# A change to a kernel

A Trainium2 kernel in Tile for eight cores. Each change is traced through the code before it is run; then its result is given, and at the end why.

## The reference

~~~python
import numpy as np
import jax
import jax.numpy as jnp
def _softmax(x, axis=-1):
    return jax.nn.softmax(x, axis=axis)
def _gelu(x):
    return jax.nn.gelu(x, approximate=True)
def _silu(x):
    return jax.nn.silu(x)
def _sigmoid(x):
    return jax.nn.sigmoid(x)
def _layernorm(x, axis=-1, eps=1e-05):
    m = jnp.mean(x, axis=axis, keepdims=True)
    v = jnp.var(x, axis=axis, keepdims=True)
    return (x - m) / jnp.sqrt(v + eps)
def _scatter_add(tgt, idx, src, axis=0):
    return tgt.at[idx].add(src)
def _segment_sum(src, seg, n):
    return jax.ops.segment_sum(src, seg, n)
kernel_name = 'mk_rec_standalone_d1_rec_r8_d2cd60'
def setup_float32(seed: int=0):
    np.random.seed(seed)
    _w = jnp.asarray
    def _rec_inputs():
        import jax
        import jax.numpy as jnp
        _rk = jax.random.key(0)
        r_inputs = -7.10856e-05 + 0.999911 * jax.random.normal(jax.random.fold_in(_rk, 1), (2048, 128, 128), jnp.float32)
        return r_inputs
    r_inputs = _rec_inputs()
    def _L0_rec_setup():
        import jax, jax.numpy as jnp
        import numpy as np
        BS, F, E = (512, 128, 128)
        A, NH = (128, 2)
        key = jax.random.key(0)
        ks = jax.random.split(key, 12)
        s = 0.02
        return {'inputs': jax.random.normal(ks[0], (BS, F, E), dtype=jnp.float32), 'unary_w': jax.random.normal(ks[1], (NH, E), dtype=jnp.float32) * s, 'unary_b': jax.random.normal(ks[2], (NH,), dtype=jnp.float32) * s, 'wq_w': jax.random.normal(ks[3], (A, E), dtype=jnp.float32) * s, 'wq_b': jax.random.normal(ks[4], (A,), dtype=jnp.float32) * s, 'wk_w': jax.random.normal(ks[5], (A, E), dtype=jnp.float32) * s, 'wk_b': jax.random.normal(ks[6], (A,), dtype=jnp.float32) * s, 'wv_w': jax.random.normal(ks[7], (A, E), dtype=jnp.float32) * s, 'wv_b': jax.random.normal(ks[8], (A,), dtype=jnp.float32) * s, 'res_w': jax.random.normal(ks[9], (E, E), dtype=jnp.float32) * s, 'res_b': jax.random.normal(ks[10], (E,), dtype=jnp.float32) * s}
    _L0_rec_all = _L0_rec_setup()
    _L0_rec_in = {k: v for k, v in _L0_rec_all.items() if k in ('unary_w', 'unary_b', 'wq_w', 'wq_b', 'wk_w', 'wk_b', 'wv_w', 'wv_b', 'res_w', 'res_b')}
    del _L0_rec_all
    return {'r_inputs': r_inputs, 'L0_rec_unary_w': _L0_rec_in['unary_w'], 'L0_rec_unary_b': _L0_rec_in['unary_b'], 'L0_rec_wq_w': _L0_rec_in['wq_w'], 'L0_rec_wq_b': _L0_rec_in['wq_b'], 'L0_rec_wk_w': _L0_rec_in['wk_w'], 'L0_rec_wk_b': _L0_rec_in['wk_b'], 'L0_rec_wv_w': _L0_rec_in['wv_w'], 'L0_rec_wv_b': _L0_rec_in['wv_b'], 'L0_rec_res_w': _L0_rec_in['res_w'], 'L0_rec_res_b': _L0_rec_in['res_b']}
def reference_float32(r_inputs, L0_rec_unary_w, L0_rec_unary_b, L0_rec_wq_w, L0_rec_wq_b, L0_rec_wk_w, L0_rec_wk_b, L0_rec_wv_w, L0_rec_wv_b, L0_rec_res_w, L0_rec_res_b):
    import jax
    import jax.numpy as jnp
    def _L0_rec_ref(inputs, unary_w, unary_b, wq_w, wq_b, wk_w, wk_b, wv_w, wv_b, res_w, res_b):
        import jax, jax.numpy as jnp
        import numpy as np
        BS, F, E = (512, 128, 128)
        A, NH = (128, 2)
        bs = inputs.shape[0]
        n_head = unary_w.shape[0]
        attn_dim = wq_w.shape[0]
        dph = attn_dim // n_head
        unary = inputs @ unary_w.T + unary_b
        unary_weight = jax.nn.softmax(unary, axis=1).reshape(bs * n_head, -1, 1)
        query = (inputs @ wq_w.T + wq_b).reshape(bs * n_head, -1, dph)
        key = (inputs @ wk_w.T + wk_b).reshape(bs * n_head, -1, dph)
        value = (inputs @ wv_w.T + wv_b).reshape(bs * n_head, -1, dph)
        mu_query = query - query.mean(axis=1, keepdims=True)
        mu_key = key - key.mean(axis=1, keepdims=True)
        pair_weight = jnp.einsum('bnd,bmd->bnm', mu_query, mu_key) / jnp.sqrt(jnp.asarray(dph, dtype=inputs.dtype))
        pair_weight = jax.nn.softmax(pair_weight, axis=2)
        attn = unary_weight + pair_weight
        output = (attn @ value).reshape(bs, -1, attn_dim)
        output = output + inputs @ res_w.T + res_b
        return output
    y = _L0_rec_ref(r_inputs, L0_rec_unary_w, L0_rec_unary_b, L0_rec_wq_w, L0_rec_wq_b, L0_rec_wk_w, L0_rec_wk_b, L0_rec_wv_w, L0_rec_wv_b, L0_rec_res_w, L0_rec_res_b)
    return y
_drawn_inputs = setup_float32
def setup_float32(seed=0):
    import zlib
    import numpy as np
    out = dict(_drawn_inputs(seed))
    spreads = {}
    factors = {'L0_rec_unary_b': 200.0,
     'L0_rec_wq_w': 8.0,
     'L0_rec_wq_b': 8.0,
     'L0_rec_wk_w': 8.0,
     'L0_rec_wk_b': 8.0}
    for name, (base, spread) in spreads.items():
        noise = np.random.default_rng([zlib.crc32(name.encode()), seed]).standard_normal(out[name].shape)
        drawn = base * np.exp(spread * noise) if base else spread * noise
        out[name] = jnp.asarray(drawn.astype(out[name].dtype))
    for name, factor in factors.items():
        out[name] = (out[name] * factor).astype(out[name].dtype)
    return out
def setup_inputs():
    return {k: jnp.asarray(v).astype(jnp.bfloat16) for k, v in setup_float32(0).items()}
def reference(**inputs):
    out = reference_float32(**{k: v.astype(jnp.float32) for k, v in inputs.items()})
    return jax.tree.map(lambda v: v.astype(jnp.bfloat16), out)
~~~

## The kernel

This version passes the check below.

~~~python
from concourse import bass, mybir
from concourse.libnrt import logical_to_physical_core_id, PhysicalAddress
from concourse.kernels.custom_comms.operand import get_peer_info
BF = mybir.dt.bfloat16
F32 = mybir.dt.float32
AF = mybir.ActivationFunctionType
ALU = mybir.AluOpType
AX = mybir.AxisListType
NB = 6
CH = 1024
LEAD = 2
NG = 34
NG4 = 33
NG0 = 256 - 3 * NG - 4 * NG4
NGR = (NG0, NG, NG, NG, NG4, NG4, NG4, NG4)
CHUNKS = (NG // 2, NG - 2, NG)
FX = 8
LO, HI = 1e-25, 1e25
XB = 16
def input_shard_spec():
    return {}
def _pa(arm, rank):
    base = arm.logical - arm.logical % 8
    return PhysicalAddress.from_phys(
        logical_to_physical_core_id(base + rank, arm.node_id_4, trn_type="TRN2"), node_id=arm.node_id_4)
def kernel(tc, ins, outs):
    nc = tc.nc
    PE, DV, AC, PO = nc.tensor, nc.vector, nc.scalar, nc.gpsimd
    out = outs[0]
    x = ins["r_inputs"]
    outv = out[:, :, :].rearrange("(g h) f e -> g (h f e)", h=8)
    xg = x[:, :, :].rearrange("(g h) f e -> g (h f e)", h=8)
    pid = nc.sync.partition_id()
    is0 = (pid == 0)
    not0 = (pid > 0)
    far = (pid > 3)
    near = not0 * (pid < 4)
    base = nc.s_assert_within(not0 * (pid * NG - (NG - NG0)) - far * ((pid - 4) * (NG - NG4)), 0, 256 - NG,
                              skip_runtime_bounds_check_because="pid is in range(8)")
    from contextlib import ExitStack
    with ExitStack() as es:
        P1 = es.enter_context(tc.sbuf_pool(name="const", bufs=1))
        TP = es.enter_context(tc.sbuf_pool(name="tp", bufs=6))
        WP = es.enter_context(tc.sbuf_pool(name="wp", bufs=2))
        FP = es.enter_context(tc.sbuf_pool(name="fp", bufs=1))
        MP = es.enter_context(tc.sbuf_pool(name="mp", bufs=3))
        SP = es.enter_context(tc.sbuf_pool(name="sp", bufs=4))
        PQ = es.enter_context(tc.psum_pool(name="pq", bufs=2))
        PS = es.enter_context(tc.psum_pool(name="pst", bufs=2))
        PV = es.enter_context(tc.psum_pool(name="pv", bufs=1))
        PM = es.enter_context(tc.psum_pool(name="pm", bufs=2))
        xt_in = {}
        xring = [P1.tile([128, 4, 256], BF, name=f"x{k}") for k in range(XB)]
        def load_x(g):
            t = xt_in[g] = xring[g % XB]
            src = xg[bass.ds(base + g, 1)].flatten().rearrange("(c p f) -> p c f", p=128, f=256)
            if g == 0:
                for k in range(2):
                    nc.sync.dma_start(out=t[:, 2 * k:2 * k + 2], in_=src[:, 2 * k:2 * k + 2])
            else:
                nc.sync.dma_start(out=t[:], in_=src, **({} if g < NG0 else {"cond": not0 if g < NG4 else near}))
        es.enter_context(tc.manual_schedule(engines={mybir.EngineType.PE, mybir.EngineType.DVE, mybir.EngineType.Activation,
                                                     mybir.EngineType.SP}))
        load_x(0)
        wraw = P1.tile([128, 4, 128], BF, name="wraw")
        bq2 = P1.tile([2, 2, 64], BF, name="bq2")
        bk2 = P1.tile([2, 2, 64], BF, name="bk2")
        bv2 = P1.tile([2, 64], BF, name="bv2")
        rb2 = P1.tile([2, 64], BF, name="rb2")
        uw = P1.tile([2, 128], BF, name="uw")
        wnames = ("L0_rec_wq_w", "L0_rec_wk_w", "L0_rec_wv_w", "L0_rec_res_w")
        for i in range(2):
            nc.scalar.dma_start(out=wraw[:, i, :], in_=ins[wnames[i]][:, :])
        for t, n in ((bq2, "L0_rec_wq_b"), (bk2, "L0_rec_wk_b")):
            nc.sync.dma_start(out=t[:], in_=ins[n][:].rearrange("(j o d) -> j o d", j=2, o=1).to_broadcast([2, 2, 64]))
        zero = P1.tile([128, 512], BF, name="zero")
        DV.memset(zero[:], 0.0)
        warm = P1.tile([1, 1], F32, name="warm")
        DV.memset(warm[:], 0.0)
        AC.activation(warm[:], warm[:], AF.Exp)
        for i in range(2, 4):
            nc.scalar.dma_start(out=wraw[:, i, :], in_=ins[wnames[i]][:, :])
        nc.scalar.dma_start(out=uw[:], in_=ins["L0_rec_unary_w"][:, :])
        for t, n in ((bv2, "L0_rec_wv_b"), (rb2, "L0_rec_res_b")):
            nc.scalar.dma_start(out=t[:], in_=ins[n][:].rearrange("(j d) -> j d", j=2))
        for g in range(1, XB):
            load_x(g)
        idb = P1.tile([128, 128], BF, name="idb")
        PO.memset(idb[:], 0.0)
        PO.affine_select(out=idb[:], in_=idb[:], compare_op=ALU.not_equal, fill=1.0, base=0,
                         pattern=[[-1, 128]], channel_multiplier=1)
        idf = P1.tile([128, 128], F32, name="idf")
        PO.memset(idf[:], 0.0)
        PO.affine_select(out=idf[:], in_=idf[:], compare_op=ALU.not_equal, fill=1.0, base=0,
                         pattern=[[-1, 128]], channel_multiplier=1)
        hm = P1.tile([128, 4], BF, name="hm")
        DV.memset(hm[:], 0.0)
        for c in range(4):
            DV.memset(hm[32 * c:32 * c + 32, c:c + 1], 1.0 / 64)
        jsum = P1.tile([2, 4, 32], BF, name="jsum")
        DV.memset(jsum[:], 64.0)
        DV.memset(jsum[:, :, 24:32], 0.0)
        rsel = P1.tile([2, 4, 32], BF, name="rsel")
        DV.memset(rsel[:], 0.0)
        wu = P1.tile([128, 8, 32], BF, name="wu")
        DV.memset(wu[:], 0.0)
        c2 = P1.tile([2, 2], BF, name="c2")
        DV.tensor_scalar(out=c2[:], in0=idf[0:2, 0:2], scalar1=-0.5, scalar2=None, op0=ALU.add)
        lsel = P1.tile([2, 128], BF, name="lsel")
        DV.tensor_copy(lsel[:].rearrange("p (l m) -> p l m", l=2), idf[0:2, 0:2].unsqueeze(2).to_broadcast([2, 2, 64]))
        DV.tensor_scalar(out=rsel[:, :, 24:26], in0=idf[0:2, 0:2].unsqueeze(1).to_broadcast([2, 4, 2]), scalar1=128.0,
                         scalar2=None, op0=ALU.mult)
        mpj = P1.tile([128, 4, 2], F32, name="mpj")
        DV.tensor_reduce(out=mpj[:], in_=idf[:].rearrange("p (a k j) -> p a j k", a=4, j=2), axis=AX.X, op=ALU.add)
        m16 = P1.tile([128, 16], F32, name="m16")
        DV.tensor_reduce(out=m16[:], in_=idf[:].rearrange("p (a k j) -> p k a j", a=4, j=2), axis=AX.XY, op=ALU.add)
        mask = P1.tile([128, 3, 2, 2, 64], BF, name="mask")
        m12 = P1.tile([128, 3, 2, 2], F32, name="m12")
        DV.tensor_tensor(out=m12[:].rearrange("p g s h -> p (g s h)"), in0=m16[:, 0:12],
                         in1=m16[:, 12:13].to_broadcast([128, 12]), op=ALU.add)
        for g4 in range(3):
            PO.tensor_copy(mask[:, g4], m12[:, g4].unsqueeze(3).to_broadcast([128, 2, 2, 64]))
        wT = P1.tile([128, 4, 128], BF, name="wT")
        wqT = [wT[:, 0, 0:64], wT[:, 0, 64:128]]
        wkT = [wT[:, 1, 0:64], wT[:, 1, 64:128]]
        wvT = [wT[:, 2, 0:64], wT[:, 2, 64:128]]
        wrT = wT[:, 3, :]
        wqa = P1.tile([128, 64], BF, name="wqa")
        wvs = P1.tile([128, 64], BF, name="wvs")
        bqc = P1.tile([128, 2], F32, name="bqc")
        bk = P1.tile([128, 2], F32, name="bk")
        bv = P1.tile([128, 64], F32, name="bv")
        bvs = P1.tile([128, 64], F32, name="bvs")
        uT = P1.tile([128, 2], BF, name="uT")
        def weights(i0):
            pw = PQ.tile([128, 512], F32, name="pq")
            pwb = pw[:].bitcast(BF)
            for i in range(2):
                PE.transpose(pwb[:, i * 128:(i + 1) * 128], wraw[:, i0 + i, :], idb[:])
            DV.tensor_copy(wT[:, i0:i0 + 2].rearrange("p a b -> p (a b)"), pwb[:, 0:256])
        def prep_qk():
            weights(0)
            t64 = SP.tile([128, 64], F32, name="t64")
            DV.tensor_tensor(out=t64[:], in0=wqT[0], in1=wqT[1], op=ALU.add)
            DV.tensor_scalar(out=wqa[:], in0=t64[:], scalar1=0.5, scalar2=None, op0=ALU.mult)
        def prep_bias():
            pb = PQ.tile([128, 512], F32, name="pq")
            PE.matmul(pb[:, 0:2], lhsT=bq2[:].rearrange("p h d -> p (h d)"), rhs=c2[:], start=True, stop=True)
            PE.matmul(pb[:, 2:4], lhsT=bk2[:].rearrange("p h d -> p (h d)"), rhs=idb[0:2, 0:2], start=True, stop=True)
            DV.tensor_copy(bqc[:], pb[:, 0:2])
            DV.tensor_copy(bk[:], pb[:, 2:4])
        def prep_v():
            weights(2)
            pu = PM.tile([128, 512], F32, name="pm")
            pub = pu[:].bitcast(BF)
            PE.transpose(pub[:, 0:2], uw[:], idb[0:2, 0:2])
            DV.tensor_copy(uT[:], pub[:, 0:2])
            for s in range(8):
                PO.tensor_copy(wu[:, s, 4 * s:4 * s + 4].rearrange("p (h j) -> p h j", h=2),
                               uT[:].unsqueeze(1).to_broadcast([128, 2, 2]))
            pb = PQ.tile([128, 512], F32, name="pq")
            PE.matmul(pb[:, 64:128], lhsT=lsel[:], rhs=bv2[:], start=True, stop=True)
            PE.matmul(pb[:, 128:192], lhsT=jsum[:].rearrange("p a b -> p (a b)"), rhs=bv2[:], start=True, stop=False)
            PE.matmul(pb[:, 128:192], lhsT=rsel[:].rearrange("p a b -> p (a b)"), rhs=rb2[:], start=False, stop=True)
            DV.tensor_copy(bv[:], pb[:, 64:128])
            DV.tensor_copy(bvs[:], pb[:, 128:192])
            t64 = SP.tile([128, 64], F32, name="t64")
            DV.tensor_tensor(out=t64[:], in0=wvT[0], in1=wvT[1], op=ALU.add)
            DV.tensor_scalar(out=wvs[:], in0=t64[:], scalar1=64.0, scalar2=None, op0=ALU.mult)
        um2 = P1.tile([128, 2, 128], BF, name="um2")
        wz2 = P1.tile([128, 2, 64], BF, name="wz2")
        onec = P1.tile([128, 1], BF, name="onec")
        DV.memset(onec[:], 1.0)
        vts = []
        for k in range(3):
            v = P1.tile([128, 16, 65], BF, name=f"v{k}")
            PO.memset(v[:, :, 64:65], 1.0)
            vts.append(v)
        slots = [P1.tile([128, 7, CH + FX], BF, name=f"slot{i}") for i in range(NB)]
        fslot = slots[(NG - 1) % NB]
        PO.memset(fslot[:, :, CH:], 1.0)
        rv = P1.tile([128, NG, 2, 8], F32, name="rv")
        last = P1.tile([128, CH + FX], BF, name="last")
        DV.memset(last[:, CH:], 1.0)
        cc = es.enter_context(tc.collective(replica_groups=[list(range(8))], shared_outs=[s[:] for s in slots], sems=2 * NB + 1))
        arr, creds, junk = cc.sems[:NB], cc.sems[NB:2 * NB], cc.sems[2 * NB]
        mines = {}
        def exchange(r):
            mine, slot, w = mines.pop(r), slots[r % NB], (CH if r < NG - 1 else CH + FX)
            for arm in tc.SwitchCoreId([mybir.EngineType.Pool], n=128):
                rank = arm.logical % 8
                if rank:
                    pi = get_peer_info(arm.pa, _pa(arm, 0))
                    if r >= NB:
                        cc.wait_inc(creds[r % NB], 1, block_collective=True)
                    w0 = 0 if r < NGR[rank] else CH
                    cc.remote_dma(slot[:, rank - 1, w0:w], mine[:, w0:w], remote_sem=arr[r % NB], pid=pi.peer_pid,
                                  routing_id=pi.peer_routing_id, dma_engine_mask=pi.peer_dma_mask)
                else:
                    if r == 0:
                        cc.wait_entry_barrier(synchronizes=[slot[:]])
                    n, c = 0, r + LEAD
                    for q in range(1, 8):
                        s = _pa(arm, q)
                        n += bin(get_peer_info(s, arm.pa).peer_dma_mask).count("1")
                        if NB <= c < NG:
                            pi = get_peer_info(arm.pa, s)
                            m = pi.peer_dma_mask & -pi.peer_dma_mask
                            cc.remote_sem_update(creds[c % NB], pid=pi.peer_pid, routing_id=pi.peer_routing_id,
                                                 dma_engine_mask=m, release=[slots[c % NB][:]] if q == 1 else [],
                                                 local_sem=junk)
                    if r == NG - 1:
                        cc.wait_inc(junk, 7 * (NG - NB), block_collective=True)
                    cc.wait_inc(arr[r % NB], n, acquire=[slot[:]])
            for q in range(8):
                if r >= NGR[q]:
                    continue
                src = mine[:, 0:CH] if q == 0 else slot[:, q - 1, 0:CH]
                dst = outv[sum(NGR[:q]) + r].rearrange("(c p f) -> p c f", p=128, f=256)
                nc.sync.dma_start(out=dst, in_=src.rearrange("p (c f) -> p c f", f=256), cond=is0)
        def redo():
            xp = x[:, :, :].flatten().rearrange("(c p r e) -> c p r e", p=128, r=2, e=128)
            op = out[:, :, :].flatten().rearrange("(c p f) -> c p f", p=128, f=256)
            DV.memset(um2[:], 0.0)
            DV.memset(wz2[:], 0.0)
            with tc.For_i(0, 1024) as it:
                xi = FP.tile([128, 2, 128], BF, name="xi")
                nc.sync.dma_start(out=xi[:], in_=xp[bass.ds(it, 1)].rearrange("c p r e -> p (c r) e"))
                pt = pm()
                ptb = pt[:].bitcast(BF)
                for r in range(2):
                    PE.transpose(ptb[:, r * 128:(r + 1) * 128], xi[:, r, :], idb[:])
                xt = FP.tile([128, 256], BF, name="fxt")
                DV.tensor_copy(xt[:].rearrange("p (c r) -> p r c", r=2), ptb[:, 0:256].rearrange("p (r c) -> p r c", r=2))
                px = pm()
                for r in range(2):
                    PE.matmul(px[:, 0:4], lhsT=xi[:, r, :], rhs=hm[:], start=(r == 0), stop=(r == 1))
                xb = FP.tile([128, 16, 2], BF, name="fxb")
                DV.memset(xb[:], 0.0)
                DV.tensor_copy(xb[:, 0:4], px[:, 0:4].unsqueeze(2).to_broadcast([128, 4, 2]))
                pqb = pm()
                for h in range(2):
                    PE.matmul(pqb[64 * h:64 * h + 64, 0:2], lhsT=wqa[:], rhs=xb[:, h:4:2, 0], start=True, stop=True)
                qb = FP.tile([128, 2, 2], F32, name="fqb")
                DV.tensor_tensor(out=qb[:], in0=pqb[:, 0:2].unsqueeze(1).to_broadcast([128, 2, 2]),
                                 in1=bqc[:].unsqueeze(2).to_broadcast([128, 2, 2]), op=ALU.subtract)
                xh = xt[:].rearrange("p (s h f) -> p s h f", s=2, h=2)
                q = FP.tile([128, 2, 2, 64], BF, name="fq")
                k = FP.tile([128, 2, 2, 64], BF, name="fk")
                for j in range(2):
                    for w, dst in ((wqT, q), (wkT, k)):
                        pq = PQ.tile([128, 512], F32, name="pq")
                        for h in range(2):
                            PE.matmul(pq[64 * h:64 * h + 64, 0:128].rearrange("p (s f) -> p s f", s=2), lhsT=w[j],
                                      rhs=xh[:, :, h], start=True, stop=True)
                        pq3 = pq[:, 0:128].rearrange("p (s f) -> p s f", s=2)
                        if dst is q:
                            DV.tensor_tensor(out=q[:, :, j], in0=pq3, in1=qb[:, j].unsqueeze(2).to_broadcast([128, 2, 64]),
                                             op=ALU.subtract)
                        else:
                            AC.activation(k[:, :, j], pq3, AF.Identity, bias=bk[:, j:j + 1])
                pq = PQ.tile([128, 512], F32, name="pq")
                for c in range(4):
                    for l in range(2):
                        PE.matmul(pq[64 * l:64 * l + 64, c * 64:c * 64 + 64], lhsT=xh[:, c // 2, c % 2], rhs=wvT[l],
                                  start=True, stop=True)
                v = vts[0]
                DV.tensor_tensor(out=v[:, 0:4, 0:64], in0=pq[:, 0:256].rearrange("p (a b) -> p a b", b=64),
                                 in1=bv[:].unsqueeze(1).to_broadcast([128, 4, 64]), op=ALU.add)
                e = FP.tile([128, 2, 2, 128], BF, name="fe")
                nb = FP.tile([128, 2, 2], F32, name="fnb")
                pr = FP.tile([128, 2, 2, 128], BF, name="fp")
                for h in range(2):
                    ps = PS.tile([128, 512], F32, name="ps")
                    for s_ in range(2):
                        PE.matmul(ps[:, s_ * 128:(s_ + 1) * 128],
                                  lhsT=q[64 * h:64 * h + 64, s_].rearrange("p j f -> p (j f)"),
                                  rhs=k[64 * h:64 * h + 64, s_].rearrange("p l f -> p (l f)"), start=True, stop=True)
                    DV.tensor_reduce(out=nb[:, h], in_=ps[:, 0:256].rearrange("p (s m) -> p s m", s=2), axis=AX.X,
                                     op=ALU.max)
                    DV.tensor_scalar(out=nb[:, h], in0=nb[:, h], scalar1=-0.125, scalar2=None, op0=ALU.mult)
                    for s_ in range(2):
                        AC.activation(pr[:, h, s_], ps[:, s_ * 128:(s_ + 1) * 128], AF.Exp, scale=0.125, bias=nb[:, h, s_:s_ + 1])
                    pe = pm()
                    peb = pe[:].bitcast(BF)
                    for s_ in range(2):
                        PE.transpose(peb[:, s_ * 128:(s_ + 1) * 128], pr[:, h, s_], idb[:])
                    DV.tensor_copy(e[:, h].rearrange("p s n -> p (s n)"), peb[:, 0:256])
                pv = PV.tile([128, 2, 512], F32, name="pv")
                for r in range(2):
                    for j in range(2):
                        for c in range(4):
                            n0, o = j * 64 + r, (r * 2 + j) * 65
                            PE.matmul(pv[32 * c:32 * c + 32, 0, o:o + 65], lhsT=e[:, c % 2, c // 2, n0:n0 + 64 - r:2],
                                      rhs=v[:, c, :], start=True, stop=True, tile_position=(0, 32 * c))
                o4 = pv[:, 0, 0:260].rearrange("p (a b) -> p a b", b=65)
                ri = FP.tile([128, 4], F32, name="fri")
                DV.reciprocal(ri[:], o4[:, :, 64])
                tmp = FP.tile([128, 4, 64], F32, name="ftmp")
                DV.tensor_tensor(out=tmp[:], in0=o4[:, :, 0:64], in1=ri[:].unsqueeze(2).to_broadcast([128, 4, 64]),
                                 op=ALU.mult)
                pz = PQ.tile([128, 512], F32, name="pq")
                for s_ in range(2):
                    PE.matmul(pz[0:32, 0:128], lhsT=wu[:, s_, :], rhs=xt[:, s_ * 128:(s_ + 1) * 128], start=(s_ == 0),
                              stop=(s_ == 1))
                nm = FP.tile([32, 1], F32, name="fnm")
                DV.tensor_reduce(out=nm[:], in_=pz[0:32, 0:128], axis=AX.X, op=ALU.max, negate=True)
                ue = FP.tile([32, 128], BF, name="fue")
                us = FP.tile([32, 1], F32, name="fus")
                AC.activation(ue[:], pz[0:32, 0:128], AF.Exp, bias=nm[:], accum_out=us[:])
                ui = FP.tile([32, 1], F32, name="fui")
                DV.reciprocal(ui[:], us[:])
                DV.tensor_tensor(out=um2[0:32], in0=mask[0:32, 0].rearrange("p s h f -> p s (h f)"),
                                 in1=ue[:].unsqueeze(1).to_broadcast([32, 2, 128]), op=ALU.mult)
                pvs = pm()
                PE.matmul(pvs[0:32, 0:64], lhsT=xb[:].rearrange("p a b -> p (a b)"), rhs=wvs[:], start=True, stop=True)
                w0 = FP.tile([32, 64], F32, name="fw0")
                DV.tensor_tensor(out=w0[:], in0=pvs[0:32, 0:64], in1=bvs[0:32], op=ALU.add)
                DV.tensor_scalar(out=w0[:], in0=w0[:], scalar1=ui[:], scalar2=None, op0=ALU.mult)
                DV.tensor_tensor(out=wz2[0:32], in0=w0[:].unsqueeze(1).to_broadcast([32, 2, 64]),
                                 in1=mpj[0:32, 0].unsqueeze(2).to_broadcast([32, 2, 64]), op=ALU.mult)
                po = pm()
                for r in range(2):
                    o = po[:, r * 128:(r + 1) * 128]
                    PE.matmul(o, lhsT=um2[:].rearrange("p s a -> p (s a)")[:, r::2], rhs=wz2[:].rearrange("p j d -> p (j d)"),
                              start=True, stop=False)
                    PE.matmul(o, lhsT=xt[:, r:256:2], rhs=wrT, start=False, stop=True)
                ot = FP.tile([128, 256], BF, name="fot")
                DV.tensor_tensor(out=ot[:], in0=po[:, 0:256], in1=tmp[:].rearrange("p a b -> p (a b)"), op=ALU.add)
                nc.sync.dma_start(out=op[bass.ds(it, 1)].rearrange("c p f -> p (c f)"), in_=ot[:], cond=is0)
        S = {}
        def batch(g):
            return (0, 0) if g == 0 else ((g - 1) // 3 + 1, (g - 1) % 3)
        def groups(b):
            return [0] if b == 0 else [g for g in range(3 * b - 2, 3 * b + 1) if g < NG]
        def pm():
            return PM.tile([128, 512], F32, name="pm")
        def st_T(g, split=False):
            xin = xt_in[g]
            d = S.setdefault(g, {})
            pt = PM.tile([128, 512], F32, name="pm")
            ptb = pt[:].bitcast(BF)
            for r in range(2):
                for p in range(4):
                    PE.transpose(ptb[:, p * 256 + r * 128:p * 256 + (r + 1) * 128], xin[:, p, r * 128:(r + 1) * 128], idb[:])
            xt = TP.tile([128, 1024], BF, name="xt")
            xo, xp = xt[:].rearrange("p (a c r) -> p a r c", a=4, r=2), ptb.rearrange("p (a r c) -> p a r c", a=4, r=2)
            if split:
                DV.tensor_copy(xo[:, 0:2], xp[:, 0:2])
                AC.copy(xo[:, 2:4], xp[:, 2:4])
            else:
                AC.copy(xo, xp)
            d["xt"] = xt
        def st_xb(g, small):
            d = S.setdefault(g, {})
            xin = xt_in[g]
            px = small[:, 0:16]
            for p in range(4):
                for r in range(2):
                    PE.matmul(px[:, 4 * p:4 * p + 4], lhsT=xin[:, p, r * 128:(r + 1) * 128], rhs=hm[:],
                              start=(r == 0), stop=(r == 1))
            b, k = batch(g)
            if k == 0:
                S["xb", b] = TP.tile([128, 4, 4, 4, 2], BF, name="xb", bufs=3)
                DV.memset(S["xb", b][:, :, len(groups(b)):], 0.0)
            xb = S["xb", b]
            AC.copy(xb[:, :, k], px.rearrange("p (a c) -> p a c", a=4).unsqueeze(3).to_broadcast([128, 4, 4, 2]))
            d["xb"] = xb
            if g + XB < NG:
                load_x(g + XB)
        def st_qb(g, small):
            d = S[g]
            pqb = small[:, 0:8]
            for h in range(2):
                PE.matmul(pqb[64 * h:64 * h + 64].rearrange("p (a s) -> p a s", a=4), lhsT=wqa[:],
                          rhs=d["xb"][:, :, batch(g)[1], h::2, 0], start=True, stop=True)
            qb = SP.tile([128, 2, 8], F32, name="qb", bufs=5)
            DV.tensor_tensor(out=qb[:], in0=pqb.unsqueeze(1).to_broadcast([128, 2, 8]),
                             in1=bqc[:].unsqueeze(2).to_broadcast([128, 2, 8]), op=ALU.subtract)
            d["qb"] = qb
        def xhead(d, h):
            return d["xt"][:].rearrange("p (s h f) -> p s h f", h=2, f=64)[:, :, h, :]
        def st_Q(g, j, pool=None):
            d = S[g]
            if j == 0:
                d["q"] = WP.tile([128, 8, 2, 64], BF, name="q")
            pq = PQ.tile([128, 512], F32, name="pq") if pool is None else pool.tile([128, 512], F32, name="ps")
            for h in range(2):
                PE.matmul(pq[64 * h:64 * h + 64, :].rearrange("p (a b) -> p a b", b=64), lhsT=wqT[j], rhs=xhead(d, h),
                          start=True, stop=True)
            DV.tensor_tensor(out=d["q"][:, :, j], in0=pq[:].rearrange("p (s f) -> p s f", s=8),
                             in1=d["qb"][:, j, :].unsqueeze(2).to_broadcast([128, 8, 64]), op=ALU.subtract)
        def st_K(g, l, pool=None):
            d = S[g]
            if l == 0:
                d["k"] = WP.tile([128, 8, 2, 64], BF, name="k")
            pq = PQ.tile([128, 512], F32, name="pq") if pool is None else pool.tile([128, 512], F32, name="ps")
            for h in range(2):
                PE.matmul(pq[64 * h:64 * h + 64, :].rearrange("p (a b) -> p a b", b=64), lhsT=wkT[l], rhs=xhead(d, h),
                          start=True, stop=True)
            AC.activation(d["k"][:, :, l], pq[:].rearrange("p (s f) -> p s f", s=8), AF.Identity, bias=bk[:, l:l + 1])
        def st_V(g, qd):
            d = S[g]
            v = d["v"] = vts[g % 3]
            xt4 = d["xt"][:].rearrange("p (s h f) -> p s h f", s=8, h=2)
            pq = PQ.tile([128, 512], F32, name="pq")
            for s in range(4):
                for h in range(2):
                    c = (s * 2 + h) * 64
                    for l in range(2):
                        PE.matmul(pq[64 * l:64 * l + 64, c:c + 64], lhsT=xt4[:, qd * 4 + s, h], rhs=wvT[l],
                                  start=True, stop=True)
            DV.tensor_tensor(out=v[:, qd * 8:qd * 8 + 8, 0:64], in0=pq[:].rearrange("p (a b) -> p a b", b=64),
                             in1=bv[:].unsqueeze(1).to_broadcast([128, 8, 64]), op=ALU.add)
        def st_E(g, qd):
            d = S[g]
            if qd == 0:
                d["e"] = WP.tile([128, 2, 8, 128], BF, name="e")
            pst = [PS.tile([128, 512], F32, name="ps") for _ in range(2)]
            for s in range(4):
                sm = qd * 4 + s
                for h in range(2):
                    PE.matmul(pst[h][:, s * 128:(s + 1) * 128],
                              lhsT=d["k"][64 * h:64 * h + 64, sm].rearrange("p l f -> p (l f)"),
                              rhs=d["q"][64 * h:64 * h + 64, sm].rearrange("p l f -> p (l f)"),
                              start=True, stop=True)
            for h in range(2):
                AC.activation(d["e"][:, h, qd * 4:qd * 4 + 4, :].rearrange("p s n -> p (s n)"), pst[h][:], AF.Exp, scale=0.125)
        def st_Z(b):
            gs = groups(b)
            pz = PQ.tile([128, 512], F32, name="pq")[:, 0:128]
            for sub in range(2 * len(gs)):
                for p in range(4):
                    PE.matmul(pz[32 * p:32 * p + 32], lhsT=wu[:, sub, :],
                              rhs=S[gs[sub // 2]]["xt"][:, (2 * p + sub % 2) * 128:(2 * p + sub % 2 + 1) * 128],
                              start=(sub == 0), stop=(sub == 2 * len(gs) - 1))
            nm = SP.tile([128, 1], F32, name="nm")
            DV.tensor_reduce(out=nm[:], in_=pz, axis=AX.X, op=ALU.max, negate=True)
            ue = SP.tile([128, 128], BF, name="ue")
            us = SP.tile([128, 1], F32, name="us")
            AC.activation(ue[:], pz, AF.Exp, bias=nm[:], accum_out=us[:])
            um = WP.tile([128, 3, 2, 128], BF, name="um")
            for g4 in range(len(gs)):
                PO.tensor_tensor(out=um[:, g4], in0=mask[:, g4].rearrange("p s h f -> p s (h f)"),
                                 in1=ue[:].unsqueeze(1).to_broadcast([128, 2, 128]), op=ALU.mult)
            S["u", b] = [um, us]
        def st_vs(b, small):
            um, us = S["u", b]
            ui = SP.tile([128, 1], F32, name="ui")
            DV.reciprocal(ui[:], us[:])
            ri = SP.tile([128, 8], F32, name="ri")
            PO.tensor_scalar(out=ri[:], in0=mpj[:].rearrange("p a j -> p (a j)"), scalar1=ui[:], scalar2=None, op0=ALU.mult)
            pvs = small[:, 64:128]
            PE.matmul(pvs, lhsT=S["xb", b][:].rearrange("p a g c j -> p (a g c j)"), rhs=wvs[:], start=True, stop=True)
            wr = SP.tile([128, 64], F32, name="wr")
            AC.copy(wr[:], pvs)
            w0 = SP.tile([128, 64], F32, name="w0")
            PO.tensor_tensor(out=w0[:], in0=wr[:], in1=bvs[:], op=ALU.add)
            wz = SP.tile([128, 4, 2, 64], BF, name="wz")
            PO.tensor_tensor(out=wz[:].rearrange("p a j d -> p (a j) d"), in0=w0[:].unsqueeze(1).to_broadcast([128, 8, 64]),
                             in1=ri[:].unsqueeze(2).to_broadcast([128, 8, 64]), op=ALU.mult)
            S["u", b] = (um, wz)
        def st_check(k):
            v = rv[:, 0 if k == 0 else CHUNKS[k - 1]:CHUNKS[k]].rearrange("p g a b -> p (g a b)")
            mm = SP.tile([128, 2], F32, name="mm")
            DV.tensor_reduce(out=mm[:, 0:1], in_=v, axis=AX.X, op=ALU.min)
            DV.tensor_reduce(out=mm[:, 1:2], in_=v, axis=AX.X, op=ALU.max)
            lo = SP.tile([128, 1], F32, name="lo")
            DV.tensor_scalar(out=lo[:], in0=mm[:, 0:1], scalar1=LO, scalar2=None, op0=ALU.is_ge)
            DV.scalar_tensor_tensor(out=last[:, CH + k:CH + k + 1], in0=mm[:, 1:2], scalar=HI, in1=lo[:],
                                    op0=ALU.is_le, op1=ALU.mult)
        def st_PV(g, hf):
            d = S[g]
            pv = PV.tile([128, 2, 512], F32, name="pv")
            for pp in range(2):
                p = hf * 2 + pp
                for r in range(2):
                    for j in range(2):
                        for c in range(4):
                            s, h = c // 2, c % 2
                            sm = 2 * p + s
                            n0 = j * 64 + r
                            o = (r * 2 + j) * 65
                            PE.matmul(pv[32 * c:32 * c + 32, pp, o:o + 65], lhsT=d["e"][:, h, sm, n0:n0 + 64 - r:2],
                                      rhs=d["v"][:, sm * 2 + h, :], start=True, stop=True, tile_position=(0, 32 * c))
            o4 = pv[:, :, 0:260].rearrange("p q (a b) -> p q a b", b=65)
            ri = rv[:, g, hf].rearrange("p (q a) -> p q a", q=2)
            DV.reciprocal(ri, o4[:, :, :, 64])
            d["o4"] = o4, ri
        def st_norm(g, hf):
            d = S[g]
            o4, ri = d["o4"]
            tmp = d["tmp", hf] = WP.tile([128, 2, 4, 64], BF, name="tmp", bufs=4)
            DV.tensor_tensor(out=tmp[:], in0=o4[:, :, :, 0:64],
                             in1=ri.unsqueeze(3).to_broadcast([128, 2, 4, 64]), op=ALU.mult)
            if hf == 1 and g + 1 in CHUNKS:
                st_check(CHUNKS.index(g + 1))
        def st_add(g, hf):
            d = S[g]
            if hf == 0:
                mines[g] = MP.tile([128, CH], BF, name="mine") if g < NG - 1 else last
            (PO if g < NG - 1 else DV).tensor_tensor(out=mines[g][:, hf * 512:hf * 512 + 512], in0=d["rs", hf][:],
                             in1=d["tmp", hf][:].rearrange("p q a b -> p (q a b)"), op=ALU.add)
        def st_R(g, hf):
            d = S[g]
            b, g4 = batch(g)
            um, wz = S["u", b]
            pr = PM.tile([128, 512], F32, name="pm")
            p4 = pr[:].rearrange("p (q r a) -> p r q a", q=2, r=2)
            for r in range(2):
                PE.matmul(p4[:, r], lhsT=um[:, g4].rearrange("p s a -> p (s a)")[:, r::2],
                          rhs=wz[:, hf * 2:hf * 2 + 2].rearrange("p q j d -> p q (j d)"), start=(r == 0), stop=False,
                          skip_group_check=True)
            for pp in range(2):
                p = hf * 2 + pp
                for r in range(2):
                    PE.matmul(p4[:, r, pp], lhsT=d["xt"][:, p * 256 + r:(p + 1) * 256:2], rhs=wrT, start=False, stop=True,
                              skip_group_check=True)
            rs = d["rs", hf] = SP.tile([128, 512], BF, name="rs")
            if hf == 0:
                AC.copy(rs[:], pr[:])
            else:
                DV.tensor_copy(rs[:], pr[:])
        T = st_T
        def PVn(g, hf):
            st_PV(g, hf)
            st_norm(g, hf)
        pd = PV.tile([128, 2, 512], F32, name="pv")
        def warm_up(k):
            for i in range(k):
                PE.matmul(pd[:, i % 2, :], lhsT=zero[:, 0:128], rhs=zero[:], start=True, stop=True)
        warm_up(7)
        prep_qk()
        T(0)
        st_xb(0, pm())
        prep_bias()
        warm_up(3)
        st_K(0, 0)
        st_qb(0, pm())
        st_K(0, 1, PS)
        st_Q(0, 0)
        st_Q(0, 1, PS)
        prep_v()
        T(1)
        st_E(0, 0)
        st_V(0, 0)
        st_Z(0)
        st_xb(1, pm())
        st_E(0, 1)
        st_V(0, 1)
        st_K(1, 0)
        st_qb(1, pm())
        st_vs(0, pm())
        PVn(0, 0)
        st_K(1, 1)
        st_Q(1, 0)
        PVn(0, 1)
        st_Q(1, 1)
        T(2)
        st_R(0, 0)
        st_add(0, 0)
        st_E(1, 0)
        st_R(0, 1)
        st_add(0, 1)
        st_xb(2, pm())
        exchange(0)
        st_V(1, 0)
        st_V(1, 1)
        st_E(1, 1)
        T(3)
        st_qb(2, pm())
        st_K(2, 0)
        st_Q(2, 0)
        st_xb(3, pm())
        st_Z(1)
        st_K(2, 1)
        st_Q(2, 1)
        T(4)
        st_V(2, 0)
        st_V(2, 1)
        st_qb(3, pm())
        st_vs(1, pm())
        st_xb(4, pm())
        S["qb"] = 4
        vs_todo = None
        for t in range(2, NG + 1):
            n, b, f = t + 1, t - 1, t + 3
            q_ok, e_ok, f_ok = n < NG, t < NG, f < NG
            if q_ok:
                st_K(n, 0)
                st_Q(n, 0)
            if e_ok:
                st_E(t, 0)
            st_PV(b, 0)
            if q_ok:
                st_V(n, 0)
            st_norm(b, 0)
            if q_ok:
                st_V(n, 1)
            if vs_todo is not None:
                st_vs(vs_todo, pm())
                vs_todo = None
            st_R(b, 0)
            st_add(b, 0)
            if f_ok:
                T(f)
            if q_ok:
                st_Q(n, 1)
                st_K(n, 1)
            if t + 2 < NG:
                st_qb(t + 2, pm())
            if e_ok:
                st_E(t, 1)
            PVn(b, 1)
            if f_ok and (f % 3 == 0 or f == NG - 1):
                vs_todo = (f + 2) // 3
                st_Z(vs_todo)
            if f_ok:
                st_xb(f, pm())
            st_R(b, 1)
            st_add(b, 1)
            exchange(b)
        okr = P1.tile([128, 2], BF, name="okr")
        DV.tensor_reduce(out=okr[:, 0:1], in_=fslot[:, :, CH:],
                         axis=AX.XY, op=ALU.min)
        DV.tensor_reduce(out=okr[:, 1:2], in_=last[:, CH:], axis=AX.X, op=ALU.min)
        ok = P1.tile([128, 1], BF, name="ok")
        DV.tensor_tensor(out=ok[:], in0=okr[:, 0:1], in1=okr[:, 1:2], op=ALU.mult)
        pc = pm()
        PE.matmul(pc[0:1, 0:1], lhsT=ok[:], rhs=onec[:], start=True, stop=True)
        cnt = P1.tile([1, 1], mybir.dt.int32, name="cnt")
        DV.tensor_copy(cnt[:], pc[0:1, 0:1])
        nok = nc.values_load(cnt[0:1, 0:1], min_val=0, max_val=128)
        with tc.If(nok < 128, preferred_fallthrough_block=False):
            redo()
~~~

## The check

Each version is built for the chip and then run in the instruction-level simulator with its race detector on. The run must end, and the outputs must be finite and agree with the reference within bounds. A version can fail by a data race, a semaphore race, a deadlock, NaN or inf, wrong values, a read of memory that it has not written, or a refusal by the build. The simulator fills memory that was never written with NaN and refuses most reads of bytes that still belong to an earlier tile. Tile gives a tile its slot at its first write; tiles of one tag take their slots in the order in which the code first writes them, while other ready work may be reordered; a deadlock over slots is found when the kernel is built. The race detector takes semaphore waits and drains, with what follows from them, as order. Queue order serves between TensorE's matmuls and transposes, except in the row-tile case below; on another engine it does not order a compute instruction's write after an earlier compute instruction's read, whatever the distance. It also counts as data races, when nothing orders them, two engines on one PSUM bank and 32-partition quadrant, reads included; two matmuls from different row tiles of one tiling mode into one bank and quadrant; and two Pool instructions in which different Q7 cores both read or both write the same 16 partitions, the cores being counted from each operand's start partition. A wait on an engine's compute instruction covers its earlier compute instructions. Most reads of SBUF or PSUM bytes last written under another tensor's name are refused, padding included.

## Change 1, to the kernel above

~~~diff
--- before.py
+++ after.py
@@ -399,11 +399,11 @@
                 PE.matmul(pq[64 * h:64 * h + 64, :].rearrange("p (a b) -> p a b", b=64), lhsT=wkT[l], rhs=xhead(d, h),
                           start=True, stop=True)
             AC.activation(d["k"][:, :, l], pq[:].rearrange("p (s f) -> p s f", s=8), AF.Identity, bias=bk[:, l:l + 1])
-        def st_V(g, qd):
+        def st_V(g, qd, pool=None):
             d = S[g]
             v = d["v"] = vts[g % 3]
             xt4 = d["xt"][:].rearrange("p (s h f) -> p s h f", s=8, h=2)
-            pq = PQ.tile([128, 512], F32, name="pq")
+            pq = PQ.tile([128, 512], F32, name="pq") if pool is None else pm()
             for s in range(4):
                 for h in range(2):
                     c = (s * 2 + h) * 64
@@ -581,44 +581,39 @@
         st_qb(3, pm())
         st_vs(1, pm())
         st_xb(4, pm())
-        S["qb"] = 4
-        vs_todo = None
         for t in range(2, NG + 1):
-            n, b, f = t + 1, t - 1, t + 3
+            n, b, f, z = t + 1, t - 1, t + 3, t + 2
             q_ok, e_ok, f_ok = n < NG, t < NG, f < NG
+            z_ok = z < NG and (z % 3 == 0 or z == NG - 1)
             if q_ok:
                 st_K(n, 0)
                 st_Q(n, 0)
+                st_V(n, 0, PM)
             if e_ok:
                 st_E(t, 0)
             st_PV(b, 0)
-            if q_ok:
-                st_V(n, 0)
+            if z_ok:
+                st_Z((z + 2) // 3)
             st_norm(b, 0)
             if q_ok:
-                st_V(n, 1)
-            if vs_todo is not None:
-                st_vs(vs_todo, pm())
-                vs_todo = None
-            st_R(b, 0)
-            st_add(b, 0)
-            if f_ok:
-                T(f)
-            if q_ok:
+                st_V(n, 1, PM)
                 st_Q(n, 1)
                 st_K(n, 1)
-            if t + 2 < NG:
-                st_qb(t + 2, pm())
+            if z < NG:
+                st_qb(z, pm())
             if e_ok:
                 st_E(t, 1)
             PVn(b, 1)
-            if f_ok and (f % 3 == 0 or f == NG - 1):
-                vs_todo = (f + 2) // 3
-                st_Z(vs_todo)
             if f_ok:
                 st_xb(f, pm())
+            if z_ok:
+                st_vs((z + 2) // 3, pm())
+            st_R(b, 0)
+            st_add(b, 0)
             st_R(b, 1)
             st_add(b, 1)
+            if f_ok:
+                T(f)
             exchange(b)
         okr = P1.tile([128, 2], BF, name="okr")
         DV.tensor_reduce(out=okr[:, 0:1], in_=fslot[:, :, CH:],
~~~

### Trace

1. The hunks in order.
 - `st_V` gains `pool`; when given, its PSUM tile comes from `pm()` (tag "pm", bufs=2) instead of tag "pq".
 - The loop drops `S["qb"]` and `vs_todo`, and adds `z = t + 2` and `z_ok`.
 - `st_V(n, 0, PM)` moves ahead of `st_E(t, 0)`. `st_Z` moves after `st_PV(b, 0)`, for the batch ending at z.
 - `st_V(n, 1, PM)`, `st_Q(n, 1)`, `st_K(n, 1)` and `st_qb(z)` follow `st_norm(b, 0)`.
 - `st_vs` moves after `st_xb(f)`. `st_R(b, 0)` and `st_add(b, 0)` move after that.
 - `T(f)` moves to just before `exchange(b)`, so it now follows `st_xb(f)`. It touches tag "xt" and ring `xring`.

2. `st_V` in "pm". The two tags have the same shape, [128, 512] F32, one 2 KiB bank. PE fills it in column blocks of 64, and the `DV.tensor_tensor` that adds `bv` reads it whole. Could a third live "pm" tile block the first two? Each "pm" tile in the loop is filled and drained by its own stage function before the next stage asks for one. `st_V(n, 0)` is drained by DVE, `st_V(n, 1)` by DVE, `st_qb` by DVE, `st_xb` and `st_vs` by ACT, `st_R` by ACT or DVE, `T` by ACT. With two slots, each first write needs only a drain that stands earlier in the code, so no slot cycle appears.

3. Target of the earlier `st_V`. `vts[g % 3]`: at t=2, n=3 writes vts[0] while `st_PV(1, ...)` will read vts[1] and `st_E(2)` needs no v. The previous owner of vts[0] is group 0, read by `PVn(0, 1)` before the loop. At t=16, n=17 takes vts[2]; its former owner is group 14, read at t=15, and `st_PV(15)` reads vts[0]. At t=32, n=33 takes vts[0], former owner 30, read at t=31. The old values are finished with, and Tile tracks the WAR.

4. Producers for Q, K, V and qb. At t=2, n=3: `T(3)`, `st_xb(3)` and `st_qb(3)` stand before the loop. `st_qb(4)` at t=2 needs xb(4), written by `st_xb(4)` before the loop. At t=3, n=4 needs xt(4), also from before the loop. At t=4, n=5 needs xt(5), written by `T(5)` at the end of t=2. At t=32, n=33 needs `T(33)`, at the end of t=30. Each is present.

5. `st_Z` and `st_vs`. `z_ok` first holds at t=4, z=6: batch (6+2)//3 = 2, groups 4, 5, 6. `T(6)` ended t=3, and `st_xb(6)` was in t=3. `st_R(4, ...)`, the first user of batch 2, comes at t=5. The last is t=31, z=33: batch 11, groups 31, 32, 33; its first user is `st_R(31)` at t=32. Does `st_xb(f)`, which opens the next batch's xb just ahead of `st_vs`, steal its slot? f=7 at t=4 opens batch 3; with `bufs=3`, batches 1, 2 and 3 fit. `um` has two slots: batch 2 takes batch 0's, last read by `st_R(0, 1)`, while batch 1 stays for `st_R(3)`. This closes.

6. Slots for xt: `bufs=6`. `T(f)` at t takes the slot of group f-6 = t-3, whose last reader `st_R(t-3, 1)` belongs to the trip at t-2. It closes. PV has one slot: `st_norm(b, 0)` reads `o4` before `PVn(b, 1)` refills it; `st_Z` in between uses "pq" only. This also holds.

7. `T(f)` after `st_xb(f)`. Does `st_xb` do anything to the raw input that `T` still needs? Its last lines are
 `if g + XB < NG:`
 `load_x(g + XB)`
 and `load_x` does `t = xt_in[g] = xring[g % XB]`, followed by `nc.sync.dma_start(out=t[:], in_=src, ...)`. With XB = 16, group g+16 uses the same buffer as g. The old loop had `T(f)` above `st_xb(f)`, so both readers of xring[f % 16] preceded the reload in code order.

8. By hand, t=2, f=5: `st_xb(5, pm())` reads `xt_in[5]`, which is xring[5], through the `hm` matmuls, then calls `load_x(21)`, which writes xring[21 % 16] = xring[5]. Afterwards `T(5)` takes `xin = xt_in[5]`, the same xring[5]. Tile derives dependences from the trace order, so the DMA is the writer and the eight transposes wait for it as a RAW. They transpose group 21, not group 5. No race arises, because the wait exists; the bytes are initialised and belong to the same tensor, so no read is refused.

9. How far it goes. The condition f+16 < 34 holds for f = 5 to 17. NG0 = 256 - 102 - 132 = 22, so `load_x(21)` has no condition and runs on every core. For f=6, `load_x(22)` carries `cond=not0`: core 0 skips it and keeps the right bytes, while other cores are overwritten. At t=15, f=18: 34 < 34 is false, no reload, and `T(18)` is right. At t=30, f=33, likewise. So core 0 gets group 5 wrong, cores 1 to 3 get 5 to 17 wrong, and cores 4 to 7 get 5 to 16 wrong (`load_x(33)` is under `near`).

10. Does anything downstream repair it? `xt` feeds Q, K, V, the unary scores and the residual `wrT` matmul. Only xb comes from the right group. The output rows of group 5 therefore become, in the main, those of group 21. Would `redo()` recompute them? It runs only if a reciprocal leaves [1e-25, 1e25]. Group 21 is ordinary normal data, and the query mean from group 5 only shifts scores modestly, so the sums stay in range and the guard stays at 128. Values remain finite.

11. Forecast: slots, v buffers and batch order close. The certain fault, on every schedule, is `load_x(f + 16)` being traced before `T(f)` on the same ring buffer. Outputs should be finite but belong to another group's input, which is far outside any bound.

Verdict before the run: it gives wrong values (chance of passing: 3 in 100).

### Result

The version gave wrong values.

~~~text
AssertionError: relative error 8.139091e-01 > 2e-2
assert 0.8139090931667771 < 0.02
~~~

## Trying a fix

Steps 7 to 9 found the fault: `load_x(f + XB)` inside `st_xb(f)` refills the ring buffer ahead of `T(f)`. The message's 0.8139 against 2e-2 fits groups 5 to 17 transposed from another group's rows. Both readers must precede the reload, with `T(f)` kept at the trip's end.

~~~diff
--- before.py
+++ after.py
@@ -605,6 +605,4 @@
                 st_E(t, 1)
             PVn(b, 1)
-            if f_ok:
-                st_xb(f, pm())
             if z_ok:
                 st_vs((z + 2) // 3, pm())
@@ -615,4 +613,5 @@
             if f_ok:
                 T(f)
+                st_xb(f, pm())
             exchange(b)
         okr = P1.tile([128, 2], BF, name="okr")
~~~

`T(f)` and then the `hm` matmuls read the buffer before `load_x(f + 16)`, so Tile makes the reload wait. The first user of xb(f) is `st_qb` one trip later, and `st_vs` needs only groups up to z = f - 1. A new batch's xb now opens after `st_vs`, well inside three slots. Every "pm" tile is still drained before the next two need it. A hidden fault in the other moved stages is the remaining risk. Chance of passing: 93 in 100.

The patched version passed the check.

The run confirms that the patched version passes in the simulator, with both moved hunks tested only together; it was not run on a chip. The patch cures the fault. It gives up the place of `st_xb(f)` ahead of `st_vs` and both `st_R` calls. No prologue call needs mending.

"groups 5 to 17" is true of cores 1 to 3 only: core 0 is wrong in group 5, cores 4 to 7 in 5 to 16.

## Why change 1 failed

Tile takes dependences from the order in which the code traces the accesses, so it orders a reload and a reader on one buffer either way round, and the code's order decides which bytes the reader gets. Before change 1, `T(g)` stood before `st_xb(g)` at every call, in the lines before the loop and in the loop.

A chip would be harmed too: the program itself orders the wrong data.

The trace in hindsight. Steps 7 to 9 decided it: the reload inside `st_xb`, the shared ring index, and the range of f with its per-core conditions. Recounted, NG0 is 22, `load_x(21)` is unconditional, and `load_x(33)` runs on cores 1 to 3 only. That makes 1 group on core 0, 13 on each of cores 1 to 3 and 12 on each of cores 4 to 7, or 88 of 256.

Step 10 rested on an estimate that the reciprocals stay within 1e-25 to 1e25. The result supports it, since `redo()` would have rewritten every output row from `x`. The failing run reached the comparison, so the slot questions of steps 2, 5 and 6 did not end in a deadlock. The pass of the patched version, which keeps the other moves of change 1, bears out steps 2 to 6 as well, except for the order in step 5 that opens the next batch's xb ahead of `st_vs`.

To carry over. When a stage that reads a ring buffer is moved, find the line that refills that ring slot, even inside another stage function, and check that every reader of the old contents is still traced before it. Tile orders accesses by trace order, so a misplaced reload yields clean wrong data and no race.
